# A change to a kernel

A Trainium2 kernel in raw Bass. Each change is traced through the code before it is run; then its result is given, and at the end why.

## The inputs

The reference program's inputs, by name, type and shape:

~~~text
x: float32 [64, 128, 512]
adj: float32 [64, 128, 128]
L0_gnn_Wq: float32 [512, 512]
L0_gnn_Wk: float32 [512, 512]
L0_gnn_Wv: float32 [512, 512]
L0_gnn_Wo: float32 [512, 512]
L1_gnn_router_w: float32 [512, 4]
L1_gnn_router_b: float32 [4]
L1_gnn_expert_w: float32 [4, 512, 512]
L1_gnn_bn_gamma: float32 [4, 512]
L1_gnn_bn_beta: float32 [4, 512]
~~~

## The kernel

This version passes the check below. Parts that the changes do not touch are left out, as marked.

~~~python
from contextlib import ExitStack
import concourse.bass as bass
from concourse import mybir
F32 = mybir.dt.float32
F32R = mybir.dt.float32r
I32 = mybir.dt.int32
ALU = mybir.AluOpType
ACT = mybir.ActivationFunctionType
X = mybir.AxisListType.X
HEADS = 16
EPS = 1e-5
def wait(engine, semaphore, value):
    if not isinstance(value, int) or value > 0:
        engine.wait_ge(semaphore, value)
def exact_product(nc, out, a_hi, a_lo, b_hi, b_lo):
    terms = [t for k in range(len(a_hi)) for t in ((a_hi[k], b_hi[k]), (a_hi[k], b_lo[k]), (a_lo[k], b_hi[k]))]
    for n, (a, b) in enumerate(terms):
        last = nc.tensor.matmul(out, a, b, start=(n == 0), stop=(n == len(terms) - 1))
    return last
def keep_clock_up(nc, pe, out, ident, transposes):
    with pe.Fori(0, transposes // 4):
        for _ in range(4):
            nc.tensor.transpose(out, ident[:], ident[:])
def halves_combined(nc, bn, mean_sum, mean_diff, m2):
    nc.vector.tensor_tensor(mean_sum[:], bn[:, :, 1], bn[:, :, 4], ALU.add)
    nc.vector.tensor_tensor(mean_diff[:], bn[:, :, 1], bn[:, :, 4], ALU.subtract)
    return nc.vector.tensor_tensor(m2[:], bn[:, :, 2], bn[:, :, 5], ALU.add)
def scaled_moments(nc, count, mean_sum, mean_diff, m2, neg_mean):
    nc.vector.tensor_scalar(neg_mean[:], mean_sum[:], -0.5, None, ALU.mult)
    nc.vector.tensor_tensor(mean_diff[:], mean_diff[:], mean_diff[:], ALU.mult)
    return nc.vector.tensor_scalar(m2[:], m2[:], 1.0 / count, EPS, ALU.mult, ALU.add)
def attention_layer(nc, ctx, sem, ident, x, adj, weights, x1_dram, expert_w, shared):
    w_hi, w_raw, w_raw_loaded, ew_hi_ready, ew_split, x1_in, x1_loaded = shared
    B, N, D = x.shape
    PAIRS = B // 2
    KC = D // 128
    R = 4
    C = HEADS // R
    HD = D // HEADS
    STEPS = 2 * C
    SCALE = float(D) ** -0.5
    STACKS = 16 * 3 * R
    PROBT_SLOTS = 8
    def sb(name, shape, dt=F32):
        return ctx.enter_context(nc.sbuf_tensor(name, shape, dt))
    def ps(name, shape):
        return ctx.enter_context(nc.psum_tensor(name, shape, F32))
    w_lo = sb("w_lo", [N, 4, KC, D], F32R)
    x_in, h = x1_in[:, 0:2], x1_in[:, 2:4]
    hT_hi = sb("hT_hi", [128, KC, 2, N], F32R)
    hT_lo = sb("hT_lo", [128, KC, 2, N], F32R)
    Q_LO, Q_HI, K_HI, K_LO = range(4)
    qk = sb("qk", [128, 4, 2, C, N], F32R)
    stack = sb("stack", [3 * HD, 2, R, 2, C, N], F32R)
    v = sb("v", [N, 2, D])
    logits = sb("logits", [N, 4, R, N])
    prob = sb("prob", [N, 4, R, N])
    probT = sb("probT", [N, PROBT_SLOTS, R, N])
    o_hi = sb("o_hi", [128, C, N], F32R)
    o_lo = sb("o_lo", [128, C, N], F32R)
    x_res = sb("x_res", [N, 2, D])
    adj_in = sb("adj_in", [N, 2, N])
    adj2 = sb("adj2", [N, 2, N])
    bn = sb("bn", [N, 2, 6])
    mean_sum = sb("mean_sum", [N, 2])
    mean_diff = sb("mean_diff", [N, 2])
    m2 = sb("m2", [N, 2])
    var_eps = sb("var_eps", [N, 2])
    neg_mean = sb("neg_mean", [N, 2])
    minus_half = sb("minus_half", [N, 2])
    rstd = sb("rstd", [N, 2])
    shift = sb("shift", [N, 2])
    neg_max = sb("neg_max", [N, 4, R])
    abs_max = sb("abs_max", [N, 4, R])
    row_sum = sb("row_sum", [N, 4, R])
    inv_sum = sb("inv_sum", [N, 4, R])
    norm = sb("norm", [N, 4, R])
    scores_ps = ps("scores_ps", [N, 2, R, N])
    probT_ps = ps("probT_ps", [N, 2, R, N])
    o_ps = ps("o_ps", [128, C, N])
    bank = ps("bank", [128, 3, 512])
    w_loaded = [sem(f"w_loaded{n}") for n in range(4)]
    w_hi_ready, w_split = sem("w_hi_ready"), sem("w_split")
    x_loaded, var_ready, rstd_ready, shift_ready, h_ready = map(
        sem, ("x_loaded", "var_ready", "rstd_ready", "shift_ready", "h_ready"))
    bn_done, halves_done, scaled_done = sem("bn_done"), sem("halves_done"), sem("scaled_done")
    h_transposed, hT_hi_ready, hT_split = sem("h_transposed"), sem("hT_hi_ready"), sem("hT_split")
    qk_projected, qk_hi_ready, qk_split = sem("qk_projected"), sem("qk_hi_ready"), sem("qk_split")
    stacked = [sem("stacked0"), sem("stacked1")]
    v_projected, v_copied = sem("v_projected"), sem("v_copied")
    adj_loaded, adj_doubled = sem("adj_loaded"), sem("adj_doubled")
    scored, logits_ready, neg_max_ready, abs_max_ready = map(
        sem, ("scored", "logits_ready", "neg_max_ready", "abs_max_ready"))
    exp_done, inverted, norm_ready, normed = map(sem, ("exp_done", "inverted", "norm_ready", "normed"))
    transposed, probT_ready, applied = sem("transposed"), sem("probT_ready"), sem("applied")
    o_hi_ready, o_split, o_projected = sem("o_hi_ready"), sem("o_split"), sem("o_projected")
    x_res_loaded = [sem("x_res_loaded0"), sem("x_res_loaded1")]
    x1_ready = sem("x1_ready")
    x1_stored = [sem("x1_stored0"), sem("x1_stored1")]
    half_ready = sem("half_ready")
    PE_ORDER = """S0 T6' H1' O0'
                  S1 T7' Q0
                  S2 T0 W4' W5' W6' W7' Q1
                  S3 T1 Q2
                  S4 T2 Q3
                  S5 T3 O1'
                  S6 T4 W0 W1 W2 W3 V0
                  S7 T5 H0 V1"""
    ACT_ORDER = """H1' C6' E0
                   C7' E1
                   C0 Q0 O1' E2
                   V1' Q1 C1 E3
                   Q2 C2 E4
                   Q3 C3 E5
                   C4 A0 O0 E6
                   A1 V0 C5 H0 E7"""
    DVE_ORDER = """R7' L0 H1' B0
                   N0 R0 L1 X0' B1
                   N1 L2 R1 Q0 O1' B2
                   R2 L3 Q1 B3
                   M R3 L4 Q2 B4
                   R4 Q3 L5 B5
                   L6 R5 X1' B6
                   O0 R6 L7 H0 B7"""
    POOL_ORDER = "P7' D1' P0 P1 P2 P3 G P4 D0 P5 P6"
    SP_ORDER = "X K1' J Z1' Y0' Z0 K0 Y1'"
    AHEAD = {"sp": dict(X=2, J=1, K=1), "pe": dict(Q=1, V=1, H=2), "act": dict(Q=1, V=1, H=2, A=2),
             "dve": dict(Q=1, H=2, N=2, M=2), "pool": dict(G=2, D=1)}
    START = {("act", -2): "U0 A0 A1 H0", ("act", -1): "H1' U1 U2 Q0 Q1 U3 Q2 Q3 A0 A1 V0 H0",
             ("dve", -2): "N0 N1 M U0 H0", ("dve", -1): "H1' U1 U2 N0 N1 Q0 Q1 U3 M Q2 Q3 H0",
             ("sp", 0): "X K1' J Z1' Y0' Z0 W K0 Y1'",
             ("sp", PAIRS - 1): "K1' F Z1' Y0' Z0 Y1'",
             ("act", PAIRS): "C6' F0 C7' O1' F1", ("dve", PAIRS): "R7' F0 X0' O1' X1' F1"}
    Q_BANK, V_BANK, O_BANK, H_BANK = (2, 1, 0, 2), (2, 0), (1, 1), (1, 2)
    def tokens(engine, order, i):
        for t in (START.get((engine, i), order) if isinstance(i, int) else order).split():
            pair = 0 if t[0] in "UF" else i + (AHEAD[engine].get(t[0], 0) - t.endswith("'"))
            if not isinstance(pair, int) or 0 <= pair < PAIRS:
                yield t[0], int(t[1:].strip("'") or 0), pair
    def raw_weights(n):
        return (logits, prob, probT)[n % 3][:, 0:4].rearrange("p k r n -> p k (r n)")
    def exists(pair):
        return not isinstance(pair, int) or pair < PAIRS
    def run(engine, body):
        for i in (-2, -1, 0, 1):
            body(i)
        with engine.Fori(2, PAIRS - 2) as i:
            body(i)
        for i in (PAIRS - 2, PAIRS - 1, PAIRS):
            body(i)
    with nc.Block() as block:
        @block.sync
        def _(sp):
            sp.dma_start(x_in[:], x[0:2].rearrange("g n f -> n g f")).then_inc(x_loaded, 16)
            for n, w in enumerate(weights):
                if n >= 3:
                    sp.wait_ge(w_split, n - 2)
                sp.dma_start(raw_weights(n), w.rearrange("(k p) f -> p k f", p=128)).then_inc(w_loaded[n], 16)
            def body(i):
                for token, g, j in tokens("sp", SP_ORDER, i):
                    if token == "F":
                        for place in range(2):
                            sp.wait_ge(h_transposed, 2 * PAIRS)
                            sp.dma_start(x1_in[:, 2 * place:2 * place + 2], x1_dram[2 * place:2 * place + 2].rearrange("g n f -> n g f")).then_inc(x1_loaded[place], 16)
                    elif token == "W":
                        for e, loaded in enumerate(w_raw_loaded):
                            sp.dma_start(w_raw[:, e].bitcast(F32), expert_w[e].rearrange("(k p) f -> p k f", p=128)).then_inc(loaded, 16)
                    elif token == "X" and not (isinstance(j, int) and j == 0):
                        wait(sp, h_ready, 2 * j)
                        sp.dma_start(x_in[:], x[bass.ds(2 * j, 2)].rearrange("g n f -> n g f")).then_inc(x_loaded, 16)
                    elif token == "J":
                        wait(sp, adj_doubled, 2 * j)
                        sp.dma_start(adj_in[:], adj[bass.ds(2 * j, 2)].rearrange("g n m -> n g m")).then_inc(adj_loaded, 16)
                    elif token == "Z":
                        wait(sp, x1_stored[g], 16 * j)
                        sp.dma_start(x_res[:, g, :], x[bass.ds(2 * j + g, 1)].rearrange("g n f -> n (g f)")).then_inc(x_res_loaded[g], 16)
                    elif token == "Y":
                        wait(sp, x1_ready, 2 * j + g + 1)
                        sp.dma_start(x1_dram[bass.ds(2 * j + g, 1)].rearrange("g n f -> n (g f)"), x_res[:, g, :]).then_inc(x1_stored[g], 16)
                    elif token == "K":
                        wait(sp, qk_split, 4 * (j + 1))
                        wait(sp, scored, STEPS * (j - 1) + C * (g + 1))
                        for s, (a, b) in enumerate(((Q_HI, K_HI), (Q_LO, K_HI), (Q_HI, K_LO))):
                            for r in range(R):
                                sp.dma_start(
                                    stack[HD * s:HD * s + HD, g, r].bitcast(F32).rearrange("p t c n -> p t (c n)"),
                                    qk[HD * r:HD * r + HD, a:b + 1:b - a, g].bitcast(F32).rearrange("p t c n -> p t (c n)"),
                                ).then_inc(stacked[g], 16)
            run(sp, body)
            for g in range(2):
                sp.wait_ge(x1_stored[g], 16 * PAIRS)
        @block.gpsimd
        def _(pool):
            nc.gpsimd.memset(minus_half[:], -0.5).then_inc(half_ready, 1)
            pool.wait_ge(half_ready, 1)
            def body(i):
                for token, k, j in tokens("pool", POOL_ORDER, i):
                    if token == "P":
                        slot = k % 4
                        wait(pool, norm_ready, STEPS * j + k + 1)
                        nc.gpsimd.tensor_tensor(prob[:, slot], prob[:, slot],
                                                norm[:, slot].unsqueeze(2).to_broadcast([N, R, N]),
                                                ALU.mult).then_inc(normed, 1)
                    elif token == "G":
                        wait(pool, var_ready, j + 1)
                        wait(pool, h_ready, 2 * j)
                        nc.gpsimd.tensor_tensor(rstd[:], var_eps[:], minus_half[:], ALU.pow).then_inc(rstd_ready, 1)
                        wait(pool, rstd_ready, j + 1)
                        nc.gpsimd.tensor_tensor(shift[:], neg_mean[:], rstd[:], ALU.mult).then_inc(shift_ready, 1)
                    elif token == "D":
                        wait(pool, adj_loaded, 16 * (j + 1))
                        wait(pool, logits_ready, STEPS * (j - 1) + C * (k + 1))
                        nc.gpsimd.tensor_tensor(adj2[:, k], adj_in[:, k], adj_in[:, k], ALU.add).then_inc(adj_doubled, 1)
            run(pool, body)
        @block.scalar
        def _(act):
            def body(i):
                for token, k, j in tokens("act", ACT_ORDER, i):
                    slot = k % 4
                    if token == "U":
                        act.wait_ge(w_loaded[k], 16)
                        nc.scalar.activation(w_hi[:, k], raw_weights(k), ACT.Copy).then_inc(w_hi_ready, 1)
                    elif token == "F":
                        act.wait_ge(qk_projected, 4 * PAIRS)
                        act.wait_ge(v_projected, 2 * PAIRS)
                        act.wait_ge(w_raw_loaded[k], 16)
                        nc.scalar.activation(w_hi[:, k], w_raw[:, k].bitcast(F32), ACT.Copy).then_inc(ew_hi_ready, 1)
                    elif token == "E":
                        wait(act, neg_max_ready, STEPS * j + k + 1)
                        wait(act, transposed, STEPS * j + k - 3)
                        for r in range(R):
                            last = nc.scalar.activation(prob[:, slot, r], logits[:, slot, r], ACT.Exp,
                                                        bias=neg_max[:, slot, r:r + 1],
                                                        accum_out=row_sum[:, slot, r:r + 1])
                        last.then_inc(exp_done, 1)
                    elif token == "C":
                        wait(act, transposed, STEPS * j + k + 1)
                        wait(act, applied, STEPS * j + k - PROBT_SLOTS + 1)
                        nc.scalar.activation(probT[:, k % PROBT_SLOTS], probT_ps[:, k % 2], ACT.Copy).then_inc(probT_ready, 1)
                    elif token == "O":
                        wait(act, applied, STEPS * j + C * (k + 1))
                        wait(act, o_projected, 2 * j + k)
                        nc.scalar.activation(o_hi[:], o_ps[:], ACT.Copy).then_inc(o_hi_ready, 1)
                    elif token == "Q":
                        wait(act, qk_projected, 4 * j + k + 1)
                        if k == 0:
                            for g in range(2):
                                wait(act, stacked[g], STACKS * j)
                        t, c = (Q_HI, K_HI)[k // 2], 2 * (k % 2)
                        nc.scalar.activation(qk[:, t, :, c:c + 2].rearrange("p g c n -> p c g n"),
                                             bank[:, Q_BANK[k]].rearrange("p (c g n) -> p c g n", c=2, g=2),
                                             ACT.Copy).then_inc(qk_hi_ready, 1)
                    elif token == "V":
                        wait(act, v_projected, 2 * j + k + 1)
                        wait(act, applied, STEPS * (j - 1) + C * (k + 1))
                        nc.scalar.activation(v[:, k], bank[:, V_BANK[k]], ACT.Copy).then_inc(v_copied, 1)
                    elif token == "A":
                        wait(act, shift_ready, j + 1)
                        wait(act, h_transposed, 2 * (j - 1) + k + 1)
                        nc.scalar.activation(h[:, k], x_in[:, k], ACT.Relu, bias=shift[:, k:k + 1],
                                             scale=rstd[:, k:k + 1]).then_inc(h_ready, 1)
                    elif token == "H":
                        wait(act, h_transposed, 2 * j + k + 1)
                        nc.scalar.activation(hT_hi[:, :, k], bank[:, H_BANK[k]].rearrange("p (c n) -> p c n", n=N),
                                             ACT.Copy).then_inc(hT_hi_ready, 1)
            run(act, body)
        @block.vector
        def _(dve):
            def body(i):
                for token, k, j in tokens("dve", DVE_ORDER, i):
                    slot = k % 4
                    if token == "U":
                        dve.wait_ge(w_hi_ready, k + 1)
                        nc.vector.tensor_tensor(w_lo[:, k], raw_weights(k), w_hi[:, k], ALU.subtract).then_inc(w_split, 1)
                    elif token == "F":
                        dve.wait_ge(ew_hi_ready, k + 1)
                        nc.vector.tensor_tensor(w_raw[:, k], w_raw[:, k].bitcast(F32), w_hi[:, k], ALU.subtract).then_inc(ew_split, 1)
                    elif token == "L":
                        wait(dve, scored, STEPS * j + k + 1)
                        wait(dve, exp_done, STEPS * j + k - 3)
                        if k % C == 0:
                            wait(dve, adj_doubled, 2 * j + k // C + 1)
                            if isinstance(j, int) and j == 0:
                                dve.wait_ge(w_split, 4)
                        nc.vector.scalar_tensor_tensor(
                            out=logits[:, slot], in0=scores_ps[:, k % 2], scalar=SCALE,
                            in1=adj2[:, k // C].unsqueeze(1).to_broadcast([N, R, N]),
                            op0=ALU.mult, op1=ALU.add).then_inc(logits_ready, 1)
                        wait(dve, logits_ready, STEPS * j + k + 1)
                        nc.vector.tensor_reduce(neg_max[:, slot], logits[:, slot], X, ALU.max,
                                                negate=True).then_inc(neg_max_ready, 1)
                    elif token == "B":
                        nc.vector.tensor_reduce(abs_max[:, slot], logits[:, slot], X, ALU.max,
                                                apply_absolute_value=True).then_inc(abs_max_ready, 1)
                    elif token == "R":
                        wait(dve, exp_done, STEPS * j + k + 1)
                        wait(dve, abs_max_ready, STEPS * j + k + 1)
                        nc.vector.reciprocal(inv_sum[:, slot], row_sum[:, slot]).then_inc(inverted, 1)
                        wait(dve, inverted, STEPS * j + k + 1)
                        wait(dve, normed, STEPS * j + k - 3)
                        nc.vector.scalar_tensor_tensor(
                            out=norm[:, slot], in0=abs_max[:, slot], scalar=0.0, in1=inv_sum[:, slot],
                            op0=ALU.not_equal, op1=ALU.mult).then_inc(norm_ready, 1)
                    elif token == "O":
                        wait(dve, o_hi_ready, 2 * j + k + 1)
                        nc.vector.tensor_tensor(o_lo[:], o_ps[:], o_hi[:], ALU.subtract).then_inc(o_split, 1)
                    elif token == "X":
                        wait(dve, o_projected, 2 * j + k + 1)
                        wait(dve, x_res_loaded[k], 16 * (j + 1))
                        nc.vector.tensor_tensor(x_res[:, k], bank[:, O_BANK[k]], x_res[:, k],
                                                ALU.add).then_inc(x1_ready, 1)
                    elif token == "Q":
                        wait(dve, qk_hi_ready, 4 * j + k + 1)
                        hi, lo = ((Q_HI, Q_LO), (K_HI, K_LO))[k // 2]
                        c = 2 * (k % 2)
                        nc.vector.tensor_tensor(qk[:, lo, :, c:c + 2].rearrange("p g c n -> p c g n"),
                                                bank[:, Q_BANK[k]].rearrange("p (c g n) -> p c g n", c=2, g=2),
                                                qk[:, hi, :, c:c + 2].rearrange("p g c n -> p c g n"),
                                                ALU.subtract).then_inc(qk_split, 1)
                    elif token == "N":
                        wait(dve, x_loaded, 16 * (j + 1))
                        nc.vector.bn_stats(bn[:, k], x_in[:, k]).then_inc(bn_done, 1)
                    elif token == "M":
                        wait(dve, bn_done, 2 * (j + 1))
                        halves_combined(nc, bn, mean_sum, mean_diff, m2).then_inc(halves_done, 1)
                        wait(dve, halves_done, j + 1)
                        wait(dve, shift_ready, j)
                        scaled_moments(nc, D, mean_sum, mean_diff, m2, neg_mean).then_inc(scaled_done, 1)
                        wait(dve, scaled_done, j + 1)
                        nc.vector.scalar_tensor_tensor(out=var_eps[:], in0=mean_diff[:], scalar=0.25, in1=m2[:],
                                                       op0=ALU.mult, op1=ALU.add).then_inc(var_ready, 1)
                    elif token == "H":
                        wait(dve, hT_hi_ready, 2 * j + k + 1)
                        nc.vector.tensor_tensor(hT_lo[:, :, k], bank[:, H_BANK[k]].rearrange("p (c n) -> p c n", n=N),
                                                hT_hi[:, :, k], ALU.subtract).then_inc(hT_split, 1)
            run(dve, body)
        @block.tensor
        def _(pe):
            def body(i):
                for token, k, j in tokens("pe", PE_ORDER, i):
                    g, c, slot = k // C, k % C, k % 4
                    if token == "S":
                        if c == 0:
                            wait(pe, stacked[g], STACKS * (j + 1))
                        wait(pe, logits_ready, STEPS * j + k - 1)
                        for r in range(R):
                            last = nc.tensor.matmul(scores_ps[:, k % 2, r], stack[:, g, r, 0, c], stack[:, g, r, 1, c],
                                                    start=True, stop=True)
                        last.then_inc(scored, 1)
                    elif token == "T":
                        wait(pe, normed, STEPS * j + k + 1)
                        wait(pe, probT_ready, STEPS * j + k - 1)
                        for r in range(R):
                            last = nc.tensor.transpose(probT_ps[:, k % 2, r], prob[:, slot, r], ident[:])
                        last.then_inc(transposed, 1)
                    elif token == "W":
                        wait(pe, probT_ready, STEPS * j + k + 1)
                        if c == 0:
                            wait(pe, v_copied, 2 * j + g + 1)
                            wait(pe, o_split, 2 * j + g)
                        for r in range(R):
                            f = HD * (R * c + r)
                            last = nc.tensor.matmul(o_ps[HD * r:HD * r + HD, c], v[:, g, f:f + HD], probT[:, k % PROBT_SLOTS, r],
                                                    start=True, stop=True)
                        last.then_inc(applied, 1)
                    elif token == "O":
                        wait(pe, o_split, 2 * j + k + 1)
                        if isinstance(j, int) and j == 0 and k == 0:
                            pe.wait_ge(w_split, 4)
                        if exists(j + 2):
                            wait(pe, *((hT_split, 2 * (j + 2) + 1), (qk_split, 4 * (j + 2) + 2))[k])
                        else:
                            wait(pe, x1_ready, 2 * j + k)
                        exact_product(nc, bank[:, O_BANK[k]], [o_hi[:, c] for c in range(C)], [o_lo[:, c] for c in range(C)],
                                      [w_hi[:, 3, c] for c in range(C)], [w_lo[:, 3, c] for c in range(C)]
                                      ).then_inc(o_projected, 1)
                    elif token == "Q":
                        if isinstance(j, int) and j == 0 and k % 2 == 0:
                            pe.wait_ge(w_split, k // 2 + 1)
                        wait(pe, *((hT_split, 2 * (j + 1)), (x1_ready, 2 * (j - 2) + 1), (v_copied, 2 * j),
                                   (qk_split, 4 * j + 1))[k])
                        for half in range(2):
                            m = 128 * (2 * (k % 2) + half)
                            last = exact_product(nc, bank[:, Q_BANK[k], 256 * half:256 * half + 256],
                                                 [w_hi[:, k // 2, kc, m:m + 128] for kc in range(KC)],
                                                 [w_lo[:, k // 2, kc, m:m + 128] for kc in range(KC)],
                                                 [hT_hi[:, kc] for kc in range(KC)], [hT_lo[:, kc] for kc in range(KC)])
                        last.then_inc(qk_projected, 1)
                    elif token == "V":
                        if isinstance(j, int) and j == 0 and k == 0:
                            pe.wait_ge(w_split, 3)
                        wait(pe, qk_split, 4 * j + (4, 3)[k])
                        exact_product(nc, bank[:, V_BANK[k]], [hT_hi[:, kc, k] for kc in range(KC)],
                                      [hT_lo[:, kc, k] for kc in range(KC)],
                                      [w_hi[:, 2, kc] for kc in range(KC)], [w_lo[:, 2, kc] for kc in range(KC)]
                                      ).then_inc(v_projected, 1)
                    elif token == "H":
                        wait(pe, h_ready, 2 * j + k + 1)
                        wait(pe, *((x1_ready, 2 * (j - 2)), (v_copied, 2 * (j - 1) + 1))[k])
                        for kc in range(KC):
                            last = nc.tensor.transpose(bank[:, H_BANK[k], 128 * kc:128 * kc + 128],
                                                       h[:, k, 128 * kc:128 * kc + 128], ident[:])
                        last.then_inc(h_transposed, 1)
            keep_clock_up(nc, pe, bank[:, 0, 0:128], ident, 40)
            run(pe, body)
def expert_layer(nc, ctx, sem, ident, x1_dram, adj_t, router_w, router_b, gamma, beta, out_dram, y, shared):
    ew_hi, w_raw, w_raw_loaded, ew_hi_ready, ew_split, x1_in, x1_loaded = shared
    B, N, D = x1_dram.shape
    E = w_raw.shape[1]
    KC = D // 128
    G = 4
    GROUPS = B // G
    STORED = 5
    STAYED = GROUPS - STORED
    assert STORED <= STAYED
    def sb(name, shape, dt=F32):
        return ctx.enter_context(nc.sbuf_tensor(name, shape, dt))
    def ps(name, shape):
        return ctx.enter_context(nc.psum_tensor(name, shape, F32))
    ew_lo = w_raw
    h2 = sb("h2", [N, G, D])
    outs = sb("outs", [N, STAYED, G, D])
    square = sb("square", [N, 2, D])
    adjT = sb("adjT", [N, G, N + 1])
    z_hi = sb("z_hi", [128, G, KC, N], F32R)
    z_lo = sb("z_lo", [128, G, KC, N], F32R)
    mean_h = sb("mean_h", [128, KC, G])
    sums = sb("sums", [N, 2, E, D])
    rw = sb("rw", [128, KC, E])
    rb = sb("rb", [2, E])
    expert_less_e = sb("expert_less_e", [2, E])
    score = sb("score", [2, E])
    score_max = sb("score_max", [2, 1])
    candidate = sb("candidate", [2, E])
    first = sb("first", [2, 1])
    top1 = sb("top1", [2, B // 2], I32)
    bn = sb("bn2", [N, G, 6])
    mean_sum = sb("mean_sum2", [N, G])
    mean_diff = sb("mean_diff2", [N, G])
    m2 = sb("m22", [N, G])
    var_eps = sb("var_eps2", [N, G])
    neg_mean = sb("neg_mean2", [N, G])
    minus_half = sb("minus_half2", [N, E * KC])
    rstd = sb("rstd2", [N, G])
    shift = sb("shift2", [N, G])
    ones = adjT[0:2, 3, 0:128]
    gamma_sb = sb("gamma_sb", [128, E, KC])
    beta_sb = sb("beta_sb", [128, E, KC])
    is_expert = adjT[0:2, 0, 0:E * B // 2].rearrange("p (e b) -> p e b", e=E)
    count = sb("count", [2, E])
    all_count = sb("all_count", [128, E])
    inv_count = sb("inv_count", [128, E])
    moment, coef = (adjT[:, place, 0:2 * E * KC].rearrange("p (t e c) -> p t e c", t=2, e=E) for place in (1, 2))
    mean_sq, var, inv_std = (adjT[:, 1, t * E * KC:(t + 1) * E * KC].rearrange("p (e c) -> p e c", e=E) for t in (2, 3, 4))
    assert KC == G
    x1_places = ([h2[:]] + [ew_hi[:, e].bitcast(F32) for e in range(E)] + [ew_lo[:, e].bitcast(F32) for e in range(E)]
                 + [z_hi[:].bitcast(F32).rearrange("p g c n -> p g (c n)"), x1_in[:]] + [z[:].bitcast(F32).rearrange("p g c n -> p g (c n)") for z in (z_lo,)])
    X1_PLACES = len(x1_places)
    affine = sums[:, 0].rearrange("p a (c n) -> p a c n", c=KC)
    adjT_ps = ps("adjT_ps", [N, G, N])
    router_ps = ps("router_ps", [128, 512])
    z_ps = ps("z_ps", [128, 2, 2, 512])
    out_ps = ps("out_ps", [N, 2, D])
    const_loaded, consts = sem("const_loaded"), sem("consts")
    adjT_loaded = [sem(f"adjT_loaded{g}") for g in range(G)]
    bn_done, halves_done, scaled_done, var_ready, rstd_ready, shift_ready, h2_ready = map(
        sem, ("bn_done2", "halves_done2", "scaled_done2", "var_ready2", "rstd_ready2", "shift_ready2", "h2_ready"))
    z_made, z_hi_ready, mean_ready, z_split = map(sem, ("z_made", "z_hi_ready", "mean_ready", "z_split"))
# ... lines 469 to 481 left out
    PE_ORDER = "P0 M1 Z0 P1 Z1 P2 M0 Z2 P3 Z3"
    ACT_ORDER = "P0 A2 Z0 P1 A3 Z1 P2 A0 Z2 P3 A1 Z3"
    DVE_ORDER = "M1 Y0 Z0 S0 Y1 N0 Z1 S1 M0 Y2 Z2 S2 Y3 Z3 S3 N1"
    POOL_ORDER = "P0 P1 N0 P2 P3 N1"
    SP_ORDER = "P0 J0 P1 X1 J1 P2 J2 P3 X0 J3"
    AHEAD = {"sp": {"X0": 2, "X1": 1, "J": 1, "P": -1}, "pe": {"P": -1, "M1": -1},
             "act": {"A0": 1, "A1": 1, "P": -1}, "dve": {"N": 1, "S": -1, "M1": -1}, "pool": {"N": 1, "P": -1}}
    START = {("act", -1): "A0 A1 U2", ("act", 0): "A2 Z0 A3 Z1 U3 A0 Z2 A1 Z3",
             ("dve", -1): "N0 N1 U2", ("dve", 0): "Y0 Z0 Y1 N0 Z1 M0 Y2 Z2 U3 Y3 Z3 N1"}
    def expert_of(group, g):
        return top1[g % 2:g % 2 + 1, bass.ds(2 * group + g // 2, 1)]
    def tokens(engine, order, i):
        ahead = AHEAD[engine]
        for t in (START.get((engine, i), order) if isinstance(i, int) else order).split():
            group = 0 if t[0] == "U" else i + (ahead.get(t, ahead.get(t[0], 0)) - t.endswith("'"))
            if not isinstance(group, int) or 0 <= group < GROUPS:
                yield t[0], int(t[1:].strip("'") or 0), group
    def run(engine, body):
        for i in (-2, -1, 0, 1, 2):
            body(i, False)
        with engine.Fori(3, STORED + 1) as i:
            body(i, False)
        body(STORED + 1, True)
        with engine.Fori(STORED + 2, GROUPS - 2) as i:
            body(i, True)
        for i in (GROUPS - 2, GROUPS - 1, GROUPS, GROUPS + 1):
            body(i, True)
    def out_of(group, g, stays):
        return outs[:, bass.ds(group - STORED if stays else group, 1), g].rearrange("p a f -> p (a f)")
    ORDER = [*range(STORED, GROUPS), *range(STORED)]
    LAST = ORDER.index(GROUPS - 1)
    def place_of(q):
        return outs[:, q if q < STAYED else q - STAYED]
    LAG = 2
    T_RING, D_RING, BACK_RING, AFFINE_RING = 3, 2, 3, 4
    ACT_CHUNKS = 3
    def t_ps(k):
        return z_ps[:, (k % T_RING) // 2, (k % T_RING) % 2]
    def d_ps(k):
        return (z_ps[:, 1, 1], router_ps[:])[k % D_RING][:, 0:N]
    def back_ps(k):
        return (out_ps[:, 0], out_ps[:, 1], adjT_ps[:].rearrange("p k n -> p (k n)"))[k % BACK_RING]
    ROW_BANKS = 6
    def row_ps(n):
        k = n % ROW_BANKS
        return out_ps[:, k] if k < 2 else z_ps[:, (k - 2) // 2, k % 2]
    with nc.Block() as block:
        @block.sync
        def _(sp):
            def body(i, stays):
                for token, g, group in tokens("sp", SP_ORDER, i):
                    if token == "X" and not (isinstance(group, int) and group == 0):
                        wait(sp, h2_ready, G * (group - 1) + 2 * g + 2)
                        sp.dma_start(x1_in[:, 2 * g:2 * g + 2], x1_dram[bass.ds(G * group + 2 * g, 2)].rearrange("g n f -> n g f")).then_inc(x1_loaded[g], 16)
                    elif token == "J":
                        wait(sp, z_made, G * (group - 1) + g + 1)
                        sp.dma_start(adjT[:, g, 0:N], adj_t[bass.ds(G * group + g, 1)].rearrange("g m n -> m (g n)")).then_inc(adjT_loaded[g], 16)
                        if isinstance(group, int) and group == 0 and g == 0:
                            for dst, src in ((rw[:], router_w), (rb[0:1], router_b), (rb[1:2], router_b), (gamma_sb[:], gamma), (beta_sb[:], beta)):
                                sp.dma_start(dst, src).then_inc(const_loaded, 16)
                    elif token == "P" and not stays:
                        wait(sp, out_copied, G * group + g + 1)
                        sp.dma_start(out_dram[bass.ds(G * group + g, 1)].rearrange("g n f -> n (g f)"), out_of(group, g, False)).then_inc(out_stored[g], 16)
            run(sp, body)
            def load_x1(q):
                if q != LAST:
                    sp.dma_start(x1_places[q % X1_PLACES], x1_dram[G * ORDER[q]:G * ORDER[q] + G].rearrange("g n f -> n g f")).then_inc(x1_chunk_loaded[q], 16)
            def load_out(q):
                sp.wait_ge(y_stored[q - STAYED], 16)
                sp.dma_start(place_of(q), out_dram[G * ORDER[q]:G * ORDER[q] + G].rearrange("g n f -> n g f")).then_inc(out_chunk_loaded[q - STAYED], 16)
            sp.wait_ge(z_made, B)
            load_x1(0)
            sp.wait_ge(out_made, B)
            for g in range(G):
                sp.wait_ge(out_stored[g], 16 * STORED)
            for q in range(1, STAYED):
                load_x1(q)
            for q in range(STAYED, GROUPS):
                load_out(q)
                if q >= X1_PLACES:
                    sp.wait_ge(y_ready, G * (q - X1_PLACES + 1))
                load_x1(q)
            for stored in y_stored:
                sp.wait_ge(stored, 16)
        @block.gpsimd
        def _(pool):
            nc.gpsimd.memset(minus_half[:], -0.5)
            for e in range(E):
                nc.gpsimd.memset(expert_less_e[:, e:e + 1], float(e - E))
            nc.gpsimd.memset(adjT[:, :, N:N + 1], 1.0 / N).then_inc(consts, 1)
            def body(i, stays):
                for token, g, group in tokens("pool", POOL_ORDER, i):
                    if token == "N":
                        if isinstance(group, int) and group == 0 and g == 0:
                            pool.wait_ge(consts, 1)
                        half = slice(2 * g, 2 * g + 2)
                        wait(pool, var_ready, 2 * group + g + 1)
                        wait(pool, h2_ready, G * (group - 1) + 2 * g + 2)
                        nc.gpsimd.tensor_tensor(rstd[:, half], var_eps[:, half], minus_half[:, half], ALU.pow).then_inc(rstd_ready, 1)
                        wait(pool, rstd_ready, 2 * group + g + 1)
                        nc.gpsimd.tensor_tensor(shift[:, half], neg_mean[:, half], rstd[:, half], ALU.mult).then_inc(shift_ready, 1)
                        if isinstance(group, int) and group == 0 and g == 1:
                            nc.gpsimd.memset(sums[:], 0.0).then_inc(consts, 1)
                            pool.wait_ge(consts, 2)
                    elif token == "P":
                        n = G * group + g
                        if g % 2 == 0:
                            wait(pool, routed, 2 * group + g // 2 + 1)
                        e = pool.value_load(expert_of(group, g), min_val=0, max_val=E - 1)
                        wait(pool, out_copied, n + 1)
                        wait(pool, summed, n)
                        total = sums[:, 0, bass.ds(e, 1)].rearrange("p a f -> p (a f)")
                        nc.gpsimd.tensor_tensor(total, total, out_of(group, g, stays), ALU.add).then_inc(summed, 1)
            run(pool, body)
            pool.wait_ge(var_all_ready, 1)
            nc.gpsimd.tensor_tensor(inv_std[:].rearrange("p e c -> p (e c)"), var[:].rearrange("p e c -> p (e c)"),
                                    minus_half[:], ALU.pow).then_inc(inv_std_ready, 1)
        @block.scalar
        def _(act):
            def body(i, stays):
                for token, g, group in tokens("act", ACT_ORDER, i):
                    n = G * group + g
                    if token == "U":
                        act.wait_ge(w_raw_loaded[g], 16)
                        nc.scalar.activation(ew_hi[:, g], w_raw[:, g].bitcast(F32), ACT.Copy).then_inc(ew_hi_ready, 1)
                    elif token == "A":
                        wait(act, shift_ready, 2 * group + g // 2 + 1)
                        wait(act, z_made, n - G + 1)
                        nc.scalar.activation(h2[:, g], x1_in[:, g], ACT.Relu, bias=shift[:, g:g + 1],
                                             scale=rstd[:, g:g + 1]).then_inc(h2_ready, 1)
                    elif token == "P":
                        wait(act, out_made, n + 1)
                        if stays:
                            act.wait_ge(out_stored[g], 16 * STORED)
                        wait(act, square_summed, n - 1)
                        nc.scalar.activation(out_of(group, g, stays), out_ps[:, g % 2], ACT.Copy).then_inc(out_copied, 1)
                        nc.scalar.activation(square[:, g % 2], out_ps[:, g % 2], ACT.Square).then_inc(squared, 1)
                    elif token == "Z":
                        wait(act, mean_ready, n + 1)
                        wait(act, out_made, n - G + 1)
                        nc.scalar.activation(z_hi[:, g].rearrange("p (a b) n -> p a b n", a=2),
                                             z_ps[:, g % 2, :, 0:2 * (N + 1)].rearrange("p a (b n) -> p a b n", b=2)[:, :, :, 0:N],
                                             ACT.Copy).then_inc(z_hi_ready, 1)
            run(act, body)
            act.wait_ge(coef_ready, 1)
            def store_y(q):
                act.wait_ge(y_ready, G * (q + 1))
                act.dma_start(y[G * ORDER[q]:G * ORDER[q] + G].rearrange("g n f -> n g f"), place_of(q)).then_inc(y_stored[q], 16)
            for k in range(B):
                e = act.value_load(expert_of(ORDER[k // G], k % G), min_val=0, max_val=E - 1)
                act.wait_ge(t_made, k + 1)
                wait(act, back_made, k - AFFINE_RING + 1)
                for c in range(ACT_CHUNKS):
                    last = nc.scalar.activation(affine[:, k % AFFINE_RING, c], t_ps(k)[:, N * c:N * c + N], ACT.Relu,
                                                bias=coef[:, 1, bass.ds(e, 1), c], scale=coef[:, 0, bass.ds(e, 1), c])
                last.then_inc(act_applied, 1)
                if k % G == 2 and k > G:
                    store_y(k // G - 1)
            store_y(GROUPS - 1)
        @block.vector
        def _(dve):
            steps = 0
            def then_wait(instruction):
                nonlocal steps
                steps += 1
                instruction.then_inc(moment_step, 1)
                dve.wait_ge(moment_step, steps)
            def count_rows():
                dve.wait_ge(routed, 2 * GROUPS)
                dve.wait_ge(z_made, B)
                nc.vector.memset(ones, 1.0)
                for e in range(E):
                    nc.vector.tensor_scalar(is_expert[:, e], top1[:], float(e), None, ALU.is_equal).then_inc(counted, 1)
                dve.wait_ge(counted, E)
                nc.vector.tensor_reduce(count[:], is_expert[:], X, ALU.add).then_inc(count_ready, 1)
            def body(i, stays):
                for token, g, group in tokens("dve", DVE_ORDER, i):
# ... lines 659 to 663 left out
                    elif token == "N":
# ... lines 665 to 673 left out
                        wait(dve, halves_done, count_to)
                        wait(dve, shift_ready, count_to - 2)
                        scaled_moments(nc, D, *of_half[1:], neg_mean[:, half]).then_inc(scaled_done, 1)
                        wait(dve, scaled_done, count_to)
                        nc.vector.scalar_tensor_tensor(out=var_eps[:, half], in0=mean_diff[:, half], scalar=0.25,
                                                       in1=m2[:, half], op0=ALU.mult, op1=ALU.add).then_inc(var_ready, 1)
                    elif token == "S":
                        if isinstance(n, int) and n == B - G:
                            count_rows()
                        if g == 0 and isinstance(group, int):
                            dve.wait_ge(routed, 2 * group + 2)
                        e = dve.value_load(expert_of(group, g), min_val=0, max_val=E - 1)
# ... lines 686 to 700 left out
                    elif token == "M":
                        r = 2 * group + g
                        if isinstance(r, int) and r == 0:
                            dve.wait_ge(consts, 2)
                            dve.wait_ge(const_loaded, 80)
# ... lines 706 to 738 left out
            for k in range(B + LAG):
# ... lines 740 to 746 left out
                if k >= LAG:
                    m = k - LAG
                    q, g = m // G, m % G
                    dve.wait_ge(back_made, m + 1)
                    if g == 0 and q != LAST:
                        dve.wait_ge(x1_chunk_loaded[q], 16)
                    nc.vector.scalar_tensor_tensor(out=place_of(q)[:, g], in0=back_ps(m), scalar=0.0,
# ... lines 754 to 756 left out
        def _(pe):
            def body(i, stays):
                for token, g, group in tokens("pe", PE_ORDER, i):
                    n = G * group + g
                    if token == "Z":
                        if isinstance(n, int) and n == 0:
                            pe.wait_ge(consts, 1)
                            pe.wait_ge(const_loaded, 80)
                        wait(pe, h2_ready, n + 1)
                        wait(pe, adjT_loaded[g], 16 * (group + 1))
                        wait(pe, z_split, n - 1)
                        wait(pe, mean_ready, n - 1)
                        for c in range(KC):
                            at = (c % 2) * (N + 1)
                            last = nc.tensor.matmul(z_ps[:, g % 2, c // 2, at:at + N + 1], h2[:, g, 128 * c:128 * c + 128],
                                                    adjT[:, g], start=True, stop=True)
                        last.then_inc(z_made, 1)
                    elif token == "M":
                        wait(pe, mean_ready, G * group + 2 * g + 2)
                        wait(pe, routed, 2 * group + g)
                        for c in range(KC):
                            last = nc.tensor.matmul(router_ps[0:2, 0:E], mean_h[:, c, 2 * g:2 * g + 2], rw[:, c],
                                                    start=(c == 0), stop=(c == KC - 1))
                        last.then_inc(router_scored, 1)
                    elif token == "P":
                        if isinstance(n, int) and n == 0:
                            pe.wait_ge(ew_split, E)
                        if g % 2 == 0:
                            wait(pe, routed, 2 * group + g // 2 + 1)
                        e = pe.value_load(expert_of(group, g), min_val=0, max_val=E - 1)
                        wait(pe, z_split, n + 1)
                        wait(pe, squared, n - 1)
                        def of_expert(w, c):
                            return w[:, bass.ds(e, 1), c].rearrange("p a f -> p (a f)")
                        exact_product(nc, out_ps[:, g % 2], [z_hi[:, g, c] for c in range(KC)], [z_lo[:, g, c] for c in range(KC)],
                                      [of_expert(ew_hi, c) for c in range(KC)], [of_expert(ew_lo, c) for c in range(KC)]
                                      ).then_inc(out_made, 1)
# ... lines 794 to 808 left out
            for k in range(B + LAG):
                if k < B:
                    q, g = k // G, k % G
                    if q >= STAYED and g == 0:
                        pe.wait_ge(out_chunk_loaded[q - STAYED], 16)
                    wait(pe, act_applied, k - T_RING + 1)
# ... lines 815 to 827 left out
def program(nc, x, adj, adj_t, wq, wk, wv, wo, router_w, router_b, expert_w, gamma, beta, y):
    B, N, D = x.shape
    x1_dram = nc.dram_tensor("x1_dram", [B, N, D], F32, kind="Internal").ap()
    out_dram = nc.dram_tensor("out_dram", [B, N, D], F32, kind="Internal").ap()
    with ExitStack() as outer:
        def sem(name):
            return outer.enter_context(nc.semaphore(name))
        ident = outer.enter_context(nc.sbuf_tensor("ident", [128, 128], F32))
        ident_step = sem("ident_step")
        with nc.Block() as block:
            @block.gpsimd
            def _(pool):
                nc.gpsimd.memset(ident[:], 0.0).then_inc(ident_step, 1)
                pool.wait_ge(ident_step, 1)
                nc.gpsimd.affine_select(out=ident[:], in_=ident[:], compare_op=ALU.not_equal, fill=1.0, base=0,
                                        pattern=[[-1, 128]], channel_multiplier=1).then_inc(ident_step, 1)
                pool.wait_ge(ident_step, 2)
        E, D = expert_w.shape[0:2]
        w_hi = outer.enter_context(nc.sbuf_tensor("w_hi", [128, 4, D // 128, D], F32R))
        w_raw = outer.enter_context(nc.sbuf_tensor("expert_w_raw", [128, E, D // 128, D], F32R))
        x1_in = outer.enter_context(nc.sbuf_tensor("x1_in", [N, 4, D], F32))
# ... lines 849 to 854 left out
def kernel(x, adj, L0_gnn_Wq, L0_gnn_Wk, L0_gnn_Wv, L0_gnn_Wo, L1_gnn_router_w, L1_gnn_router_b, L1_gnn_expert_w,
# ... lines 856 to 859 left out
    E, D = np.shape(L1_gnn_bn_gamma)
    C = D // 128
    def by_feature(a):
        return np.asarray(a).reshape(E, C, 128).transpose(2, 0, 1)
# ... lines 864 to 879 left out
    args = [nc.dram_tensor(name, a.shape, mybir.dt.from_np(a.dtype), kind="ExternalInput").ap() for name, a in arrays.items()]
    y = nc.dram_tensor("y", np.shape(x), F32, kind="ExternalOutput").ap()
# ... lines 882 to 884 left out
~~~

## The check

Each version is built for the chip and then run in the instruction-level simulator with its race detector on. The run must end, and the outputs must be finite and agree with the reference within bounds. A version can fail by a data race, a semaphore race, a deadlock, NaN or inf, wrong values, a read of memory that it has not written, or a refusal by the build. The simulator fills memory that was never written with NaN and refuses most reads of bytes that still belong to an earlier tile.

## Change 1, to the kernel above

~~~diff
--- before.py
+++ after.py
@@ -51,7 +51,7 @@
     hT_lo = sb("hT_lo", [128, KC, 2, N], F32R)
     Q_LO, Q_HI, K_HI, K_LO = range(4)
     qk = sb("qk", [128, 4, 2, C, N], F32R)
-    stack = sb("stack", [3 * HD, 2, R, 2, C, N], F32R)
+    stack = sb("stack", [128, 2, R, 2, C, N], F32R)
     v = sb("v", [N, 2, D])
     logits = sb("logits", [N, 4, R, N])
     prob = sb("prob", [N, 4, R, N])
@@ -97,7 +97,7 @@
     x_res_loaded = [sem("x_res_loaded0"), sem("x_res_loaded1")]
     x1_ready = sem("x1_ready")
     x1_stored = [sem("x1_stored0"), sem("x1_stored1")]
-    half_ready = sem("half_ready")
+    half_ready, spare_rows_zeroed = sem("half_ready"), sem("spare_rows_zeroed")
     PE_ORDER = """S0 T6' H1' O0'
                   S1 T7' Q0
                   S2 T0 W4' W5' W6' W7' Q1
@@ -207,6 +207,10 @@
                         nc.gpsimd.tensor_tensor(rstd[:], var_eps[:], minus_half[:], ALU.pow).then_inc(rstd_ready, 1)
                         wait(pool, rstd_ready, j + 1)
                         nc.gpsimd.tensor_tensor(shift[:], neg_mean[:], rstd[:], ALU.mult).then_inc(shift_ready, 1)
+                        if isinstance(j, int) and j == 0:
+                            pool.wait_ge(shift_ready, 1)
+                            nc.gpsimd.memset(stack[3 * HD:128].bitcast(F32), 0.0).then_inc(spare_rows_zeroed, 1)
+                            pool.wait_ge(spare_rows_zeroed, 1)
                     elif token == "D":
                         wait(pool, adj_loaded, 16 * (j + 1))
                         wait(pool, logits_ready, STEPS * (j - 1) + C * (k + 1))
@@ -340,6 +344,8 @@
                 for token, k, j in tokens("pe", PE_ORDER, i):
                     g, c, slot = k // C, k % C, k % 4
                     if token == "S":
+                        if isinstance(j, int) and j == 0 and k == 0:
+                            pe.wait_ge(spare_rows_zeroed, 1)
                         if c == 0:
                             wait(pe, stacked[g], STACKS * (j + 1))
                         wait(pe, logits_ready, STEPS * j + k - 1)
~~~

### Trace

1. The hunks.
- Hunk 1: `stack` grows from `[3 * HD, ...]` to `[128, ...]` partitions; the free shape `2, R, 2, C, N` and dtype F32R stay.
- Hunk 2: new semaphore `spare_rows_zeroed`.
- Hunk 3: in the Pool `G` token at `j == 0`: a wait on `shift_ready`, a memset of `stack[3 * HD:128]` viewed as F32, an increment of `spare_rows_zeroed` and a wait on it.
- Hunk 4: PE waits for `spare_rows_zeroed >= 1` at `S0` of pair 0.
- Unchanged in text: `stack[:, g, r, 0, c]` and `stack[:, g, r, 1, c]` in the score matmul now span 128 partitions.

2. Shapes. `bank[:, V_BANK[k]]` has 512 columns and is copied to `v[:, k]` of width D, so D = 512. Then HD = 32, `3 * HD` = 96, C = 4, R = 4, and N = 128. The contraction goes from 96 to 128 rows. Each partition holds 2·4·2·4·128·4 = 32768 bytes, as before. Fewer partitions still reserve their bytes on all 128, so the space total does not change.

3. Who writes each row before the first read? The `K` DMAs write `stack[HD * s:HD * s + HD, g, r]` for s = 0, 1, 2, which are partitions 0–31, 32–63 and 64–95. The memset writes 96–127 over the whole free extent: both g, all r, t and c. The two writers are disjoint, and together they cover 0–127. No later instruction writes 96–127, so the zeros hold through pair PAIRS−1. Both operands are zero there, each extra product is 0·0, and the scores keep their values.

4. Is the memset emitted, and once? `AHEAD["pool"]` has `G=2`, so `body(-2)` yields G with pair −2 + 2 = 0, an int. At i = −1, j = 1. Inside `Fori`, j is a register and `isinstance` is false. At i = PAIRS−2, j = PAIRS, which is filtered out. The semaphore goes from 0 to 1 exactly once, and both waiters ask for 1.

5. Can Pool reach it without PE's `S0`? At i = −2 on Pool, `P7'` has pair −3, `D1'` has −2, `P0`–`P6` have −2 and `D0` has −1, so all are dropped. Only G runs.
- `wait(pool, var_ready, 1)` is met by DVE `M` from `START[("dve", -2)]` = "N0 N1 M U0 H0". It needs only `x_loaded >= 16`, and its `shift_ready` wait has value 0 and is skipped.
- `h_ready` at 0 is skipped.
- `rstd_ready >= 1` and the new `shift_ready >= 1` are met by Pool's own increments.

None of these depends on PE. PE meets the new wait at i = 0, after H, Q and V of the prologue, with the memset free to have finished. No cycle forms.

6. Is `pool.wait_ge(shift_ready, 1)` ambiguous? The only incrementer is the `shift` multiply in G. The second increment comes at i = −1, later in Pool's own stream than this wait. Only the first increment can meet it.

7. Ordering of the memset against the matmul reads. The increment is attached to the memset itself by `.then_inc(spare_rows_zeroed, 1)`. The Trainium skill, in "GPSIMD Engine Reference", says an instruction completes only when all eight cores have finished and the written data has landed in SBUF. PE's `wait_ge` precedes the first S matmul, and every later S token (S1…S7, g = 1, later pairs) is issued after that wait in PE's stream. The `stacked[g]` waits still cover rows 0–95: 3·4 DMAs × 16 = 192 = STACKS.

8. Neighbours on Pool. Before the memset stands the `shift` multiply, waited on. After it comes the wait on its own semaphore, then G for pair 1 and D0 at i = −1, which touch `rstd`, `shift` and `adj2`, not `stack`. The warning about consecutive Pool instructions is met by both waits. G of pair 1 only starts later.

9. Legality. The memset target is SBUF, starts at partition 96 with 32 partitions, and is an aligned 4-byte view. The matmul has K = 128, the array height, with both operands starting at partition 0. The output `scores_ps[:, k % 2, r]` and `start=True, stop=True` are untouched. One question remains open: may an F32-typed Pool write feed an F32R matmul operand? The Trainium skill does not say. The value 0.0 needs no rounding, so the only risk is a refusal by the build, not a numeric one.

10. `kernel` and `program` are partly left out; the semaphore count rises by one.

11. Weighing. No race, ambiguous wait, cycle or unwritten read was found. The riskiest new access is the matmul's read of `stack` partitions 96–127, closed by `pe.wait_ge(spare_rows_zeroed, 1)` against the memset's increment. A build refusal over the F32 view is the residual possibility. The version is expected to pass.

Verdict before the run: it passes the check (chance of passing: 80 in 100).

### Result

The version passed the check.

## Why change 1 passed

A near version failed with a data race:

~~~text
RaceCondition: Serialization hazard (Pool instruction with Q7 core 0 writing SBUF partitions 96-111 then Pool instruction with Q7 core 6 writing SBUF partitions 96-111): the earlier instruction is Pool instruction #9 and engine Pool is only synchronized with Pool instructions through #8 when the current instruction issues; two Q7 cores both reading, or both writing, the same 16 SBUF partitions at the same time can corrupt data and hang the Pool engine (seen on trn2 hardware). Make the Pool engine wait for the earlier instruction's completion before it issues the current one.
Earlier instruction:
[cut]
~~~

From that version to this one:

~~~diff
--- before.py
+++ after.py
@@ -194,5 +194,4 @@
             nc.gpsimd.memset(minus_half[:], -0.5).then_inc(half_ready, 1)
             pool.wait_ge(half_ready, 1)
-            nc.gpsimd.memset(stack[3 * HD:128].bitcast(F32), 0.0).then_inc(spare_rows_zeroed, 1)
             def body(i):
                 for token, k, j in tokens("pool", POOL_ORDER, i):
@@ -209,4 +208,8 @@
                         wait(pool, rstd_ready, j + 1)
                         nc.gpsimd.tensor_tensor(shift[:], neg_mean[:], rstd[:], ALU.mult).then_inc(shift_ready, 1)
+                        if isinstance(j, int) and j == 0:
+                            pool.wait_ge(shift_ready, 1)
+                            nc.gpsimd.memset(stack[3 * HD:128].bitcast(F32), 0.0).then_inc(spare_rows_zeroed, 1)
+                            pool.wait_ge(spare_rows_zeroed, 1)
                     elif token == "D":
                         wait(pool, adj_loaded, 16 * (j + 1))
~~~

The most fragile place is the new Pool memset and its neighbours on Pool. The memset's operand `stack[3 * HD:128]` starts at partition 96. Q7 cores are counted from the operand's start partition, so core 0 writes 96-111. An instruction starting at partition 0 gives 96-111 to core 6. The deciding rule comes from the message: two cores writing, or reading, the same 16 partitions at once can corrupt data and hang Pool. The message names partitions, not tensors, and the two writes here go to `stack` and `rstd`.

In the near version the memset stood after `pool.wait_ge(half_ready, 1)` with no Pool wait after it. The message is cut before it names the later instruction, but the code gives it: at i = −2 only `G` survives the filter, so the next Pool instruction is the `rstd` pow, which waited only on DVE's `var_ready`. The message's pair, core 0 then core 6 on 96-111, fits this.

Here `pool.wait_ge(spare_rows_zeroed, 1)` holds the next Pool instruction, the `rstd` pow of pair 1, until the memset completes. `pool.wait_ge(shift_ready, 1)` guards the mirror case, the `shift` multiply's core 6 against the memset's core 0; a version without it is not run. The unchanged Pool instructions of this block all start at partition 0, so each partition group stays with one core.

PE's reads of rows 96-127 follow `pe.wait_ge(spare_rows_zeroed, 1)`, and zero rows add nothing to the scores. The simulator pass settles nothing about the chip.

The trace in hindsight. Step 8 decided it by finding the Pool waits on both sides of the memset. It did not name the mechanism: the page it leaned on warns of stale reads, and its remark that neighbours touch "not `stack`" gives no protection, since the hazard is by partition group. Step 11 named the PE read as riskiest; the near run points to the Pool neighbour. Step 9's F32 write into an F32R operand was not backed by a skill page; the build accepted it, and the chip behaviour is not run. Step 10 could not check the left-out lines; its count of one more semaphore follows from the printed hunk.

To carry over. When a Pool compute instruction is added whose operand starts at a different partition than its Pool neighbours (here 96 against 0), check for a Pool wait on completion both before and after it, even when the neighbours touch other tensors.
